# A change to a kernel

A Trainium2 kernel in raw Bass. Each change is traced through the code before it is run; then its result is given, and at the end why.

## The inputs

From the reference program:

~~~python
kernel_name = 'mk_xattn_ffn_d1_seqx_r4_ab06d1'
~~~

The reference program's inputs, by name, type and shape:

~~~text
x: float32 [4, 1024, 256]
ctx_1024: float32 [4, 64, 256]
mask_Bx1xSxS2_ik1: int32 [4, 1, 1024, 64]
L0_xattn_Wq: float32 [256, 256]
L0_xattn_bq: float32 [256]
L0_xattn_Wk: float32 [256, 16]
L0_xattn_bk: float32 [16]
L0_xattn_Wv: float32 [256, 16]
L0_xattn_bv: float32 [16]
L0_xattn_Wo: float32 [256, 256]
L0_xattn_bo: float32 [256]
L0_ffn_mix_kernel: float32 [3, 256]
L0_ffn_W1: float32 [9, 256, 64]
L0_ffn_b1: float32 [9, 64]
L0_ffn_W2: float32 [9, 64, 256]
L0_ffn_b2: float32 [9, 256]
L0_ffn_Wo1: float32 [256, 64]
L0_ffn_bo1: float32 [64]
L0_ffn_Wo2: float32 [64, 9]
L0_ffn_bo2: float32 [9]
L0_ffn_gamma: float32 [256]
L0_ffn_beta: float32 [256]
~~~

## The kernel

This version passes the check below. Parts that the changes do not touch are left out, as marked.

~~~python
from contextlib import ExitStack
import numpy as np
import concourse.bass as bass
from concourse import mybir
F32 = mybir.dt.float32
F32R = mybir.dt.float32r
BF16 = mybir.dt.bfloat16
I32 = mybir.dt.int32
ALU = mybir.AluOpType
ACT = mybir.ActivationFunctionType
AX = mybir.AxisListType
P = 128
B, S, D = 4, 1024, 256
SK = 64
H, DK = 16, 16
NPATH, DM = 9, 64
CH = 512
# ... lines 18 to 46 stand in the diff
        for k in range(NT):
            at = C_BC + P * (m * NT + k)
            c[:, at:at + P] = r == 32 * k + 8 * m + np.arange(P)[None, :] // DK
    c[:, C_VM:C_VM + 32] = r // 64 == np.arange(32)[None, :] // DK
    c[:, C_IO:C_IO + NPATH] = np.arange(NPATH) - NPATH
    return c
def layer_program(nc, x, ctx, mask, Wq, bq, Wk, bk, Wv, bv, Wo, bo, mixk, W1, b1, W2, b2,
                  Wo1, bo1, Wo2, bo2, gamma, beta, consts, out):
    with ExitStack() as stack:
        def sb(name, shape, dt=F32):
            return stack.enter_context(nc.sbuf_tensor(name, shape, dt))
        def sem(name):
# ... lines 59 to 65 stand in the diff
        wo = sb("wo", [P, KD, D])
        wo2 = sb("wo2", [P, NPATH])
        wk = sb("wk", [P, KD, DK])
        wk8 = sb("wk8", [P, KD, P])
        wv = sb("wv", [P, KD, DK])
        bqs = sb("bqs", [P, KD])
        bks = sb("bks", [P, 1])
        bvs = sb("bvs", [P, DK])
        bos, gms, bts = sb("bos", [P, D]), sb("gms", [P, D]), sb("bts", [P, D])
        b1s = sb("b1s", [P, NM])
        bo2s = sb("bo2s", [P, NPATH])
        mks = sb("mks", [P, 3, KD])
# ... lines 78 to 90 stand in the diff
                    sb(f"va{n}", [P, NT]), sb(f"vb{n}", [P, NT]), sb(f"ve{n}", [P, NT]), sb(f"rs{n}", [P, NT]))
# ... lines 92 to 107 stand in the diff
        rD = sb("rD", [P, P])
        osb = sb("osb", [P, KD, CH])
# ... lines 110 to 112 left out
        xm = sb("xm", [P, KD, CH])
        xmh, xml = sb("xmh", [P, KD, S], F32R), sb("xml", [P, KD, S], F32R)
# ... lines 115 to 126 stand in the diff
        gidx = sb("gidx", [P, NT])
        oh = sb("oh", [P, NT, NPATH + 1], BF16)
        x1b = sb("x1b", [P, NT, D])
        xh2f = sb("xh2f", [P, NT, D])
# ... lines 131 to 146 stand in the diff
        s_ln1v, s_ln1r, s_ln1b, s_ln1 = sem("ln1_var"), sem("ln1_rstd"), sem("ln1_bias"), sem("ln1_done")
        s_ln2s, s_ln2h, s_ln2p = sem("ln2_stats"), sem("ln2_halves"), sem("ln2_var_parts")
        s_ln2v, s_ln2r, s_ln2 = sem("ln2_var"), sem("ln2_rstd"), sem("ln2_done")
        s_ln3s, s_ln3h, s_ln3p = sem("ln3_stats"), sem("ln3_halves"), sem("ln3_var_parts")
# ... lines 151 to 162 stand in the diff
        s_wo, s_x1 = sem("wo_in_psum"), sem("x1_done")
        s_x2p, s_x2T = sem("x2T_in_psum"), sem("x2T_copied")
# ... lines 165 to 175 left out
        def at(b, per_row, n):
            return b * per_row + n
# ... lines 178 to 185 stand in the diff
            return vec.rearrange("(o n) -> o n", o=1).broadcast_to([parts, n])
        NFA, NFV, NU = NM, NM + 3, 2 * NM + 3
# ... lines 188 to 196 left out
        class Usual(Path):
            uses = ["h0", "h4", "h1", "gate", "h2", "h3", "rep0", "rep1", "rep2", "rep3", "rep4", "w2a", "w2b"]
            by_act = [u in ("h4", "h0", "h1", "h2", "h3") for u in uses]
            first = 1
# ... lines 201 to 215 left out
        class Last(Path):
            uses = ["h4", "h0", "h1", "gate", "h2", "h3", "rep0", "rep1", "rep2", "rep3", "rep4", "w2a", "w2b"]
            banks = {"h4": 4, "h0": 0, "h1": 1, "h2": 2, "h3": 3, "gate": 5, "rep0": 0, "rep1": 1, "rep2": 2, "rep3": 3,
                     "rep4": 4, "w2a": 5, "w2b": 0}
            first = 0
# ... lines 221 to 223 left out
            def bank(self, j, use):
                return self.banks[use]
            def h(self, m, rows=slice(0, P)):
                return e[rows, m, :]
# ... lines 228 to 236 stand in the diff
        last_y = xin[:, 1]
        def rows_of(m):
            return P if m < 4 else DM + NPATH
        block = stack.enter_context(nc.Block())
        @block.sync
# ... lines 242 to 264 stand in the diff
                sp.dma_start(xin[:, j], xr[:, b + 1, j]).then_inc(s_x[j], 16)
                sp.wait_ge(s_mb, at(b, NJ, j + 1))
                sp.dma_start(min_[:, j], mr[:, b + 1, j]).then_inc(s_m[j], 16)
            def store(b, j):
                sp.wait_ge(s_yo, 1 + at(b, NJ, j + 1))
# ... lines 270 to 286 stand in the diff
                for c in range(KD):
                    load(w1_32[:, c, 0:NPATH * DM].rearrange("p (n m) -> p n m", n=NPATH),
                         W1[:, c * P:(c + 1) * P, :].rearrange("n p m -> p n m"), s_wf)
                load(w1_32[:, :, NPATH * DM:], Wo1.rearrange("(c p) m -> p c m", p=P), s_wf)
                load(w2_32[:, 0:4, :], W2[0:8].rearrange("(t a) m d -> (a m) t d", a=2), s_wf)
# ... lines 292 to 294 left out
                load(b1s[:, 0:4], b1[0:8].rearrange("(t a) m -> (a m) t", a=2), s_wf)
                load(b1s[0:DM, 4:5], b1[8].rearrange("(m o) -> m o", o=1), s_wf)
                load(b1s[DM:, 4:5], bo1.rearrange("(m o) -> m o", o=1), s_wf)
                load(bo2s[:, :], row_broadcast(bo2, NPATH), s_wf)
# ... lines 299 to 311 stand in the diff
            row(B - 1, True, False)
            store(B - 1, 0)
            for half in range(2):
                sp.wait_ge(s_lyo, half + 1)
                h = slice(2 * half, 2 * half + 2)
                sp.dma_start(outr[:, B - 1, 1, h], last_y[:, h, :]).then_inc(s_out[1], 16)
            sp.wait_ge(s_out[0], 16 * B)
            sp.wait_ge(s_out[1], 16 + 16 * (B - 1) + 32)
        @block.tensor
        def _(pe):
# ... lines 322 to 325 left out
            def third_pass(out_, lhs, rhs):
                for k in range(KD):
                    mm = nc.tensor.matmul(out_, lhs(k), rhs(k), start=False, stop=(k == KD - 1))
                return mm
            def context_transposed():
                pe.wait_ge(s_ident, 16)
                pe.wait_ge(s_ctx, 16)
                for b in range(B):
                    for k in range(KD):
                        i = (k * B + b) * SK
                        mm = nc.tensor.transpose(ps[:, 3, i:i + SK], ctx_in[:, b, k * P:(k + 1) * P], ident[0:SK, 0:SK])
                mm.then_inc(s_setup_pe, 1)
            def keys():
                pe.wait_ge(s_setup_v, 2)
                pe.wait_ge(s_wk, 16 * WK_LOADS)
                for k in range(KD):
                    mm = nc.tensor.matmul(ps[:, 4, 0:B * SK].rearrange("p (b s) -> p b s", b=B), wk8[:, k, :],
                                          ctxT[:, k, :, 0, :], start=(k == 0), stop=(k == KD - 1))
                mm.then_inc(s_setup_pe, 1)
            def values():
                for b in range(B):
                    for k in range(KD):
                        mm = nc.tensor.matmul(ps[:, 1, b * DK:(b + 1) * DK], ctxT[:, k, b, :, :], wv[:, k, :],
                                              start=(k == 0), stop=(k == KD - 1))
                mm.then_inc(s_setup_pe, 1)
            def t1(b, j, bank):
# ... lines 352 to 362 stand in the diff
                    for k in range(NT):
                        mm = nc.tensor.transpose(ps[:, bank + c, k * P:(k + 1) * P], xh1[:, k, c * P:(c + 1) * P], ident)
                    mm.then_inc(s_xTp, 1)
            def wq(b, j, bank):
                pe.wait_ge(s_xTl, at(b, NJ, j + 1))
                for m in range(KD):
                    ms = slice(m * P, (m + 1) * P)
                    two_pass(ps[:, bank + m, :], (lambda k: wqh[:, k, ms], lambda k: wql[:, k, ms]), lambda k: xTh[:, k, :])
# ... lines 371 to 422 stand in the diff
                    pe.wait_ge(s_e, at(b, NJ * 4, j * 4 + 2 * half + 2))
                    for p in range(4):
                        mm = nc.tensor.matmul(ps[32 * p:32 * p + 32, half, :], vd[:, :], e[:, 4 * half + p, :],
                                              start=True, stop=True)
                mm.then_inc(s_o, 1)
                for p in range(NPAIR):
                    for k in range(NT):
                        mm = nc.tensor.matmul(ps[32 * k:32 * k + 32, 2, 0:P], cst[:, C_E + 32 * p:C_E + 32 * p + 32],
                                              e[:, p, k * P:(k + 1) * P], start=(p == 0), stop=(p == NPAIR - 1))
                mm.then_inc(s_dn, 1)
            def spread(b, j):
                pe.wait_ge(s_rd, at(b, NJ, j + 1))
                for c in range(KD):
                    for k in range(NT):
                        w = C_BC + (c * NT + k) * P
                        mm = nc.tensor.matmul(ps[:, 4 + c, k * P:(k + 1) * P], cst[:, w:w + P], rD[:, :],
                                              start=True, stop=True)
                mm.then_inc(s_bc, 1)
            def project_out(b, j, tiles):
# ... lines 442 to 444 left out
                for k in tiles:
                    for c in range(KD):
                        mm = nc.tensor.matmul(ps[:, k // 2, (k % 2) * D:(k % 2 + 1) * D], osb[:, c, k * P:(k + 1) * P],
                                              wo[:, c, :], start=(c == 0), stop=(c == KD - 1))
                mm.then_inc(s_wo, 1)
            def t2(b, j, front):
# ... lines 451 to 453 left out
                for c in range(KD):
                    for k in range(NT):
                        mm = nc.tensor.transpose(ps[:, c, k * P:(k + 1) * P], xh2[:, j, k, c * P:(c + 1) * P], ident)
# ... lines 457 to 487 left out
            def gate(b, j, L=usual):
                o = take_slot(b, j, "gate", L)
                pe.wait_ge(L.s_fa, L.read_by_act(b, j, L.tanh))
                for k in range(NT):
                    mm = nc.tensor.matmul(o[:, k * NPATH:(k + 1) * NPATH], thT[DM:, k * P:(k + 1) * P],
                                          wo2[DM:, :], start=True, stop=True)
                mm.then_inc(L.s_f, 1)
            def rep(b, j, m, L=usual):
# ... lines 496 to 498 left out
                for k in range(NT):
                    ks = slice(k * P, (k + 1) * P)
                    for a in range(2):
# ... lines 502 to 510 stand in the diff
                if k % 2 == 0 and terms == "hi":
                    take_slot(b, j, ("w2a", "w2b")[k // 2], L)
                o = ps[:, L.bank(j, ("w2a", "w2b")[k // 2]), (k % 2) * D:(k % 2 + 1) * D]
                ks = slice(k * P, (k + 1) * P)
                for m in range(NM):
                    r = rows_of(m)
                    if terms == "hi":
                        if k == 0:
                            pe.wait_ge(L.s_hh, L.count(b, j, NM, m + 1))
                        nc.tensor.matmul(o, L.hi(m, r)[:, ks], w2h[0:r, m, :], start=(m == 0), stop=False)
                        nc.tensor.matmul(o, L.hi(m, r)[:, ks], w2l[0:r, m, :], start=False, stop=False)
                    else:
                        if k == 0:
                            pe.wait_ge(L.s_hl, L.first + L.count(b, j, NM, m + 1))
                        mm = nc.tensor.matmul(o, L.lo(m, r)[:, ks], w2h[0:r, m, :], start=False, stop=(m == NM - 1))
                if k % 2 == 1 and terms == "lo":
                    mm.then_inc(L.s_f, 1)
# ... lines 528 to 531 left out
            def step(n, front, f, after):
# ... lines 533 to 541 stand in the diff
                    w1(*f, 1)
# ... lines 543 to 585 left out
                if after and f:
# ... lines 587 to 597 stand in the diff
            step((0, 0), (0, 1), None, (1, 0))
# ... lines 599 to 629 left out
        def _(act):
            def load(dst, src, s):
                act.dma_start(dst, src).then_inc(s, 16)
# ... lines 633 to 639 left out
            def wq_high():
                act.wait_ge(s_wq, 32)
                nc.scalar.activation(wqh[:, :, :], wq32, ACT.Copy).then_inc(s_wqh, 1)
            def split_ffn_weights():
                act.wait_ge(s_wf, 16 * WF_LOADS)
                nc.scalar.activation(w1h[:, :, :], w1_32, ACT.Copy).then_inc(s_w1h, 1)
# ... lines 646 to 671 stand in the diff
                    act.wait_ge(s_st, at(b, NJ * NPAIR, j * NPAIR + 2 * i + 2))
                    bank = 2 + 2 * (i % 2)
                    nc.scalar.activation(e[:, 2 * i:2 * i + 2, :], ps[:, bank:bank + 2, :], ACT.Exp).then_inc(s_e, 1)
            def pv_copy(b, j):
                act.wait_ge(s_o, at(b, NJ, j + 1))
                act.wait_ge(s_wo, at(b, 2 * NJ, 2 * j))
                nc.scalar.activation(osb[:, :, :], ps[:, 0:2, :], ACT.Copy).then_inc(s_osb, 1)
            def copy_t2(b, j):
                act.wait_ge(s_xm, at(b, NJ * KD, 0))
                for c in range(KD):
                    act.wait_ge(s_x2p, at(b, NJ * KD, j * KD + c + 1))
                    nc.scalar.activation(x2T[:, c, 1 + j * CH:1 + (j + 1) * CH], ps[:, c, :], ACT.Copy).then_inc(s_x2T, 1)
            def layernorm1_apply(b, j):
                act.wait_ge(s_xTp, at(b, NJ * KD, j * KD))
                act.wait_ge(s_ln1b, at(b, NJ, j + 1))
                for k in range(NT):
                    a = nc.scalar.activation(xh1[:, k, :], xin[:, j, k, :], ACT.Identity,
                                             bias=ln1[5][:, k:k + 1], scale=ln1[7][:, k:k + 1])
# ... lines 690 to 698 left out
            def hidden(b, j, m, L=usual):
# ... lines 700 to 709 left out
                else:
                    nc.scalar.activation(L.h(m), ps[:, bank, :], ACT.Identity, bias=b1s[:, m:m + 1]).then_inc(L.s_fa, 1)
            def keep_xh2(b, j):
                act.wait_ge(s_yg, 1 + at(b, NJ, j))
                nc.scalar.activation(xh2f[:, :, :], xh2[:, j], ACT.Copy).then_inc(s_xh2f, 1)
            def selected_hi(b, j, m, L=usual):
                act.wait_ge(L.s_fv, L.read_by_dve(b, j, m + 2))
                r = rows_of(m)
                nc.scalar.activation(L.hi(m, r), L.selected(m, r), ACT.Copy).then_inc(L.s_hh, 1)
            def step(n, front, f, after):
                if n:
                    softmax_exp(*n)
# ... lines 722 to 728 stand in the diff
                if n and not front:
# ... lines 730 to 754 left out
                if n and not front:
                    mixed_hi(n[0], 0, CH - 1)
                if after and f:
                    copies_t1(*after, 0)
            act.wait_ge(s_init, 1)
# ... lines 760 to 766 stand in the diff
            act.wait_ge(s_w1l, 1)
            act.wait_ge(s_w2l, 1)
            act.wait_ge(s_ones, 1)
            with act.Fori(1, B - 1) as r:
# ... lines 771 to 795 left out
        def _(dve):
# ... lines 797 to 801 left out
            def transposed_context_copied():
# ... lines 803 to 805 left out
                ins.then_inc(s_setup_v, 1)
            def key_weights_repeated():
                dve.wait_ge(s_wk, 16 * WK_LOADS)
                v.tensor_copy(wk8[:, :, :].rearrange("p c (h d) -> p c h d", h=8),
                              wk[:, :, :].rearrange("p c (h d) -> p c h d", h=1).broadcast_to([P, KD, 8, DK])).then_inc(s_setup_v, 1)
            def keys():
# ... lines 812 to 835 stand in the diff
            def ffn_weights_lo():
                dve.wait_ge(s_w1h, 1)
                v.tensor_tensor(w1l[:, :, :], w1_32, w1h[:, :, :].bitcast(F32), ALU.subtract).then_inc(s_w1l, 1)
# ... lines 839 to 841 left out
                v.tensor_tensor(w2l[0:r, 4, :], w2_32[0:r, 4, :], w2h[0:r, 4, :].bitcast(F32),
                                ALU.subtract).then_inc(s_w2l, 1)
                dve.wait_ge(s_w2l, 1)
                v.memset(hs[DM:, 4, :], 1.0).then_inc(s_ones, 1)
# ... lines 846 to 864 left out
            def variance(ln, sems, count, stats_count, sign=1.0):
                st, su, dm, mu, va, vb, ve, _ = ln
# ... lines 867 to 885 left out
            def layernorm1_stats(b, j):
# ... lines 887 to 891 left out
                v.tensor_scalar(mb[:, :, :, :], min_[:, j].rearrange("p k (a s) -> p k a s", a=1).broadcast_to([P, NT, 2, SK]),
                                0, MASKED, ALU.is_equal, ALU.mult).then_inc(s_mb, 1)
            def x_lo(b, j, bank):
                dve.wait_ge(s_qp, at(b, NJ * KD, j * KD))
                for c in range(KD):
# ... lines 897 to 922 stand in the diff
            def attn_normalise(b, j):
                dve.wait_ge(s_bc, at(b, NJ, j + 1))
                dve.wait_ge(s_osb, at(b, NJ, j + 1))
                v.tensor_tensor(osb[:, :, :], osb[:, :, :], ps[:, 4:6, :], ALU.mult).then_inc(s_oT, 1)
            def x1_stats(b, j, half):
# ... lines 928 to 931 left out
                v.tensor_tensor(x1[:, j, h, :], ps[:, half, :].rearrange("p (k d) -> p k d", d=D), x1[:, j, h, :],
                                ALU.add).then_inc(s_x1, 1)
# ... lines 934 to 1000 left out
            def residual(b, j, half, L=usual):
# ... lines 1002 to 1008 left out
                v.tensor_tensor(x, x, ps[:, L.bank(j, use), :].rearrange("p (k d) -> p k d", d=D), ALU.add).then_inc(L.s_fv, 1)
# ... lines 1010 to 1018 left out
            def step(n, front, f, after):
# ... lines 1020 to 1027 stand in the diff
                    early_mix(n[0])
                if f:
# ... lines 1030 to 1041 left out
                if f:
# ... lines 1043 to 1049 left out
                    if front:
                        take_max(*front, 2, banks)
                    if n:
# ... lines 1053 to 1068 stand in the diff
                if f:
                    residual(*f, 0)
# ... lines 1071 to 1083 left out
                if n and n[1] == NJ - 1 and front:
                    if not f:
                        dve.wait_ge(s_wf, 16 * WF_LOADS)
                    mix(n[0], 0)
# ... lines 1088 to 1098 stand in the diff
            values()
            step(None, (0, 0), None, (0, 1))
# ... lines 1101 to 1142 left out
            last_finish(B - 1, 1)
        @block.gpsimd
# ... lines 1145 to 1175 stand in the diff
                                cst[:, C_VM:C_VM + 32].rearrange("p (h d) -> p h d", h=2), ALU.mult).then_inc(s_km, 1)
# ... lines 1177 to 1179 left out
            def rstd1(b, j):
# ... lines 1181 to 1183 left out
                g.tensor_tensor(ln1[5][:, :], ln1[3][:, :], ln1[7][:, :], ALU.mult).then_inc(s_ln1b, 1)
# ... lines 1185 to 1212 left out
            def step(n, front, f, after):
# ... lines 1214 to 1230 left out
                if f:
# ... lines 1232 to 1241 stand in the diff
            pool.wait_ge(s_wf, 16 * WF_LOADS)
            step((0, 1), (1, 0), None, (1, 1))
            with pool.Fori(1, B - 1) as r:
# ... lines 1245 to 1250 left out
            g.tensor_tensor(x1[:, 1], x1[:, 1], bts[:, :].rearrange("p (k d) -> p k d", k=1).broadcast_to([P, NT, D]),
                            ALU.add).then_inc(s_lx1b, 1)
# ... lines 1253 to 1273 left out
~~~

## The check

Each version is built for the chip and then run in the instruction-level simulator with its race detector on. The run must end, and the outputs must be finite and agree with the reference within bounds. A version can fail by a data race, a semaphore race, a deadlock, NaN or inf, wrong values, a read of memory that it has not written, or a refusal by the build. The simulator fills memory that was never written with NaN and refuses most reads of bytes that still belong to an earlier tile. The race detector takes semaphore waits and drains, with what follows from them, as order. Queue order serves between TensorE's matmuls and transposes, except in the row-tile case below; on another engine it does not order a compute instruction's write after an earlier compute instruction's read, whatever the distance. It also counts as data races, when nothing orders them, two engines on one PSUM bank and 32-partition quadrant, reads included; two matmuls from different row tiles of one tiling mode into one bank and quadrant; and two Pool instructions in which different Q7 cores both read or both write the same 16 partitions, the cores being counted from each operand's start partition. A wait on an engine's compute instruction covers its earlier compute instructions. Most reads of SBUF or PSUM bytes last written under another tensor's name are refused, padding included.

## Change 1, to the kernel above

~~~diff
--- before.py
+++ after.py
@@ -18,29 +18,37 @@
 NJ = S // CH
 NT = CH // P
 KD = D // P
-NQ = 4
 NPAIR = H // 2
 NM = 5
 EPS = 1e-5
 MASKED = -float(2.0 ** 100)
 C_ID = 0
-C_D4 = C_ID + P
-C_IDK = C_D4 + 4 * SK
-C_SEL = C_IDK + 4 * SK
-C_E = C_SEL + NQ * 4 * SK
+C_IB = C_ID + P
+C_D4 = C_IB + P // 2
+C_D2 = C_D4 + 4 * SK
+C_MI = C_D2 + 2 * SK
+C_SM = C_MI + CH // 2
+C_E = C_SM + 2 * P // 2
 C_BC = C_E + NPAIR * 32
 C_VM = C_BC + KD * NT * P
 C_IO = C_VM + 32
 C_N = C_IO + NPATH
+def as_bf16(ones, word=0x3F80):
+    return np.where(ones, word, 0).astype(np.uint16).view(np.float32)
+def max_column(h):
+    return h % 8 // 4 * 8 + h // 8 * 4 + h % 4
 def constants():
     c = np.zeros((P, C_N), np.float32)
     r = np.arange(P)[:, None]
     hk = np.arange(4 * SK)[None, :]
     c[:, C_ID:C_ID + P] = np.eye(P)
+    c[:, C_IB:C_IB + P // 2] = as_bf16(np.eye(P))
     c[:, C_D4:C_D4 + 4 * SK] = (r % 64) // DK == hk // SK
-    c[:, C_IDK:C_IDK + 4 * SK] = r % 64 == hk % SK
-    for q in range(NQ):
-        c[:, C_SEL + q * 4 * SK:C_SEL + (q + 1) * 4 * SK] = (r % 64 < 32) & (r % 16 == 4 * q + hk // SK)
+    c[:, C_D2:C_D2 + 2 * SK] = (r % 32) // DK == hk[:, :2 * SK] // SK
+    c[:, C_MI:C_MI + CH // 2] = as_bf16(r % SK == np.arange(CH)[None, :] % SK)
+    for t in range(2):
+        head = 8 * t + 2 * (r // 32) + np.arange(2 * SK)[None, :] // SK
+        c[:, C_SM + t * SK:C_SM + (t + 1) * SK] = as_bf16(r % 16 == max_column(head), 0xBF80)
     for p in range(NPAIR):
         c[:, C_E + 32 * p:C_E + 32 * p + 32] = np.arange(32)[None, :] % 16 == 2 * p + r // 64
     for m in range(KD):
@@ -59,7 +67,6 @@
             return stack.enter_context(nc.semaphore(name))
         stack.enter_context(nc.allow_non_contiguous_dma("biases, one value per partition"))
         cst = sb("cst", [P, C_N])
-        ident_b = sb("ident_b", [P, P], BF16)
         wqh, wql = sb("wqh", [P, KD, D], F32R), sb("wql", [P, KD, D], F32R)
         w1h, w1l = sb("w1h", [P, KD, NM * P], F32R), sb("w1l", [P, KD, NM * P], F32R)
         w2h, w2l = sb("w2h", [P, NM, D], F32R), sb("w2l", [P, NM, D], F32R)
@@ -78,13 +85,10 @@
         tables = sb("tables", [P, 4])
         spare = sb("spare", [P, 4])
         halfneg = sb("halfneg", [P, NT])
-        khi = sb("khi", [P, B, SK], F32R)
-        klo = sb("klo", [P, B, SK])
         krep = sb("krep", [P, B, SK])
         vall = sb("vall", [P, B, DK])
-        kmh = sb("kmh", [P, 2, 4 * SK], F32R)
-        kml = sb("kml", [P, 2, 4 * SK], F32R)
-        kms = sb("kms", [P, NQ, 4 * SK], F32R)
+        kmx = sb("kmx", [P, 4 * SK], F32R)
+        kst = sb("kst", [P, 2 * SK])
         vd = sb("vd", [P, 2 * DK])
         def ln_buffers(n):
             return (sb(f"st{n}", [P, NT, 2, 3]), sb(f"su{n}", [P, NT, 3]), sb(f"dm{n}", [P, NT]), sb(f"mu{n}", [P, NT]),
@@ -92,16 +96,17 @@
         xin = sb("xin", [P, NJ, NT, D])
         min_ = sb("min_", [P, NJ, NT, SK], I32)
         mb = sb("mb", [P, NT, 2, SK], BF16)
-        mT = sb("mT", [P, CH])
+        mT = sb("mT", [P, NJ, CH], BF16)
         ln1 = ln_buffers("1")
         ln2 = ln_buffers("2")
         ln3 = ln_buffers("3")
         xh1 = sb("xh1", [P, NT, D])
         xTh, xTl = sb("xTh", [P, KD, CH], F32R), sb("xTl", [P, KD, CH], F32R)
-        qh = sb("qh", [P, NQ, CH], F32R)
-        ql = sb("ql", [P, NQ, CH], F32R)
+        q = sb("q", [P, KD, CH])
+        qr = sb("qr", [P, KD, CH], F32R)
         mx = sb("mx", [P, NT, H])
-        nm = sb("nm", [P, NT, 2 * H], F32R)
+        nm = sb("nm", [P, NT, 4, 2 * H], BF16)
+        nmT = sb("nmT", [P, CH], BF16)
         e = sb("e", [P, NPAIR, CH])
         ctx_in = e[0:SK, 0:2, :].rearrange("p a (b d) -> p (a b) d", d=D)
         ctxT = e[:, 2:4, :].rearrange("p c (b a s) -> p c b a s", b=B, a=2)
@@ -115,12 +120,12 @@
         hs = sb("hs", [P, NM, CH])
         h4s = sb("h4s", [P, CH])
         hmh, hml = sb("hmh", [P, NM, CH], F32R), sb("hml", [P, NM, CH], F32R)
+        lhh, lhl = sb("lhh", [P, NM - 1, CH], F32R), sb("lhl", [P, NM - 1, CH], F32R)
         wq32 = h4s[:, :].rearrange("p (c n) -> p c n", c=KD)
         hs_flat = hs[:, :, :].rearrange("p m t -> p (m t)")
         w1_32 = hs_flat[:, 0:KD * NM * P].rearrange("p (c n) -> p c n", c=KD)
         w2_32 = hs_flat[:, KD * NM * P:KD * NM * P + NM * D].rearrange("p (m n) -> p m n", m=NM)
         thT = sb("thT", [P, CH])
-        nmT = thT[0:32, :]
         gs = sb("gs", [P, NT, NPATH])
         gmax = sb("gmax", [P, NT])
         cand = sb("cand", [P, NT, NPATH])
@@ -131,16 +136,19 @@
         y = sb("y", [P, NT, D])
         ps = stack.enter_context(nc.psum_tensor("ps", [P, 8, CH], F32))
         ident = cst[:, C_ID:C_ID + P]
-        ps_b = ps[:, 2, 0:CH // 2].bitcast(BF16)
+        ident_b = cst[:, C_IB:C_IB + P // 2].bitcast(BF16)
+        mask_ident = cst[:, C_MI:C_MI + CH // 2].bitcast(BF16)
+        max_rows = cst[:, C_SM:C_SM + 2 * SK].bitcast(BF16)
+        def bf16_bank(bank):
+            return ps[:, bank, 0:CH // 2].bitcast(BF16)
         s_ident, s_rows, s_cst = sem("identity_loaded"), sem("score_constants_loaded"), sem("other_constants_loaded")
         s_ctx, s_wk, s_wq = sem("context_loaded"), sem("key_value_weights_loaded"), sem("wq_loaded")
         s_wo_in, s_wf = sem("wo_loaded"), sem("ffn_weights_loaded")
         s_x = [sem(f"x_loaded{j}") for j in range(NJ)]
         s_m = [sem(f"mask_loaded{j}") for j in range(NJ)]
-        s_init, s_kc = sem("memsets_done"), sem("constant_rows_placed")
+        s_init = sem("memsets_done")
         s_wqh, s_wql, s_w1h, s_w1l = sem("wq_hi"), sem("wq_lo"), sem("w1_hi"), sem("w1_lo")
         s_w2h, s_w2l, s_ones = sem("w2_hi"), sem("w2_lo"), sem("b2_selector_ones")
-        s_id = sem("identity_in_bf16")
         s_setup_pe, s_setup_v = sem("setup_products"), sem("setup_copies")
         s_km = sem("score_operands_built")
         s_ln1s, s_ln1h, s_ln1p = sem("ln1_stats"), sem("ln1_halves"), sem("ln1_var_parts")
@@ -151,12 +159,11 @@
         s_ln3v, s_ln3r, s_ln3 = sem("ln3_var"), sem("ln3_rstd"), sem("ln3_done")
         s_mb, s_xb = sem("mask_bias"), sem("x_plus_bo")
         s_mTp, s_mT = sem("maskT_in_psum"), sem("maskT_copied")
-        s_mrow = sem("mask_rows_placed")
         s_xTp, s_xTh, s_xTl = sem("xT_in_psum"), sem("xT_hi"), sem("xT_lo")
-        s_qp, s_qh, s_ql = sem("q_in_psum"), sem("q_hi"), sem("q_lo")
+        s_qp, s_q, s_qr = sem("q_in_psum"), sem("q_copied"), sem("q_rounded")
         s_sn, s_mx = sem("scores_for_max"), sem("max_taken")
         s_nmh, s_nm = sem("negmax_hi"), sem("negmax_split")
-        s_nTp, s_nT, s_nrow = sem("negmaxT_in_psum"), sem("negmaxT_copied"), sem("negmax_rows_placed")
+        s_nTp, s_nT = sem("negmaxT_in_psum"), sem("negmaxT_copied")
         s_st, s_e = sem("scoresT_in_psum"), sem("exp_done")
         s_o, s_dn, s_osb = sem("pv_in_psum"), sem("denominators_in_psum"), sem("pv_copied")
         s_rd, s_bc, s_oT = sem("denominators_inverted"), sem("inverse_spread"), sem("attn_normalised")
@@ -178,8 +185,10 @@
         xr = x.rearrange("b (j k p) d -> p b j k d", p=P, k=NT)
         outr = out.rearrange("b (j k p) d -> p b j k d", p=P, k=NT)
         mr = mask.rearrange("b o (j k p) s -> p (b o) j k s", p=P, k=NT)
-        def halves(par):
-            return (slice(0, 64), slice(64, 128)) if par == 0 else (slice(64, 128), slice(0, 64))
+        def quarter(g):
+            return slice(32 * g, 32 * g + 32)
+        def half_rows(a):
+            return slice(64 * a, 64 * a + 64)
         def banks_for_max(n, f):
             return (6, 2) if n and not f else (2, 4)
         def row_broadcast(vec, n, parts=P):
@@ -228,9 +237,9 @@
             def selected(self, m, r):
                 return e[0:r, m, :] if m < 4 else e[0:r, 5, :]
             def hi(self, m, r):
-                return qh[0:r, m, :] if m < 4 else xTh[0:r, 0, :]
+                return lhh[0:r, m, :] if m < 4 else xTh[0:r, 0, :]
             def lo(self, m, r):
-                return ql[0:r, m, :] if m < 4 else xTl[0:r, 0, :]
+                return lhl[0:r, m, :] if m < 4 else xTl[0:r, 0, :]
             def x(self, k):
                 return xh2[:, 1, k, :]
         usual, last = Usual(s_f, s_fa, s_fv, s_hh, s_hl), Last(s_lf, s_lfa, s_lfv, s_lhh, s_lhl)
@@ -242,23 +251,10 @@
         def _(sp):
             def load(dst, src, s):
                 sp.dma_start(dst, src).then_inc(s, 16)
-            load(ident, consts[:, C_ID:C_ID + P], s_ident)
+            load(cst[:, C_ID:C_D4], consts[:, C_ID:C_D4], s_ident)
             load(xin[:, 0], xr[:, 0, 0], s_x[0])
             load(min_[:, 0], mr[:, 0, 0], s_m[0])
             load(cst[:, C_D4:C_E], consts[:, C_D4:C_E], s_rows)
-            def twice(rows):
-                return rows.rearrange("p (o t) -> p o t", o=1).broadcast_to([rows.shape[0], 2, CH])
-            def place_mask(b, j):
-                sp.wait_ge(s_st, at(b, NJ * NPAIR, j * NPAIR))
-                sp.wait_ge(s_mT, at(b, NJ, j + 1))
-                for par in range(2):
-                    _, mrow = halves(par)
-                    sp.dma_start(qh[mrow, par::2, :].bitcast(F32), twice(mT[mrow, :])).then_inc(s_mrow, 16)
-            def place_maxima(b, j):
-                sp.wait_ge(s_nT, at(b, NJ, j + 1))
-                for par in range(2):
-                    r0 = halves(par)[1].start
-                    sp.dma_start(ql[r0:r0 + 32, par::2, :].bitcast(F32), twice(nmT)).then_inc(s_nrow, 16)
             def next_inputs(b, j):
                 sp.wait_ge(s_ln1, at(b, NJ, j + 1))
                 sp.wait_ge(s_xb, at(b, NJ, j + 1))
@@ -270,17 +266,10 @@
                 sp.dma_start(outr[:, b, j], y[:, :, :]).then_inc(s_out[j], 16)
             def row(r, feed_forward, more):
                 for j in range(NJ):
-                    front = (r, 1) if j == 0 else (r + 1, 0)
-                    if more and not feed_forward:
-                        next_inputs(r, j)
-                    if j == 0 or more:
-                        place_mask(*front)
-                    if more and feed_forward:
+                    if more:
                         next_inputs(r, j)
                     if not feed_forward and j == 0:
                         load_ffn_weights()
-                    if j == 0 or more:
-                        place_maxima(*front)
                     if feed_forward:
                         store(r - 1, j)
             def load_ffn_weights():
@@ -299,13 +288,11 @@
                 load(mks[:, :, :], mixk.rearrange("t (c p) -> p t c", p=P), s_wf)
                 load(gms[:, :], row_broadcast(gamma, D), s_wf)
                 load(bts[:, :], row_broadcast(beta, D), s_wf)
-            place_mask(0, 0)
             load(xin[:, 1], xr[:, 0, 1], s_x[1])
             load(min_[:, 1], mr[:, 0, 1], s_m[1])
             load(cst[:, C_E:], consts[:, C_E:], s_cst)
             load(bos[:, :], row_broadcast(bo, D), s_wo_in)
             load(wo[:, :, :], Wo.rearrange("(c p) n -> p c n", p=P), s_wo_in)
-            place_maxima(0, 0)
             row(0, False, True)
             with sp.Fori(1, B - 1) as r:
                 row(r, True, True)
@@ -352,11 +339,12 @@
                 pe.wait_ge(s_mb, at(b, NJ, j + 1))
                 pe.wait_ge(s_mx, at(b, NJ * NT, j * NT))
                 for k in range(NT):
-                    mm = nc.tensor.transpose(ps_b[:, k * P:(k + 1) * P], mb[:, k, :, :], ident_b[:, :])
+                    mm = nc.tensor.transpose(bf16_bank(2)[:, k * P:(k + 1) * P], mb[:, k, :, :], ident_b)
                 mm.then_inc(s_mTp, 1)
                 pe.wait_ge(s_ln1, at(b, NJ, j + 1))
                 pe.wait_ge(s_nT, at(b, NJ, j))
-                pe.wait_ge(s_ql, at(b, NJ, j))
+                pe.wait_ge(s_q, at(b, NJ * KD, j * KD))
+                pe.wait_ge(s_qr, at(b, NJ, j))
                 for c in range(KD):
                     if bank == 0:
                         pe.wait_ge(s_x2T, at(b, NJ * KD, (j - 2) * KD + c + 1))
@@ -371,52 +359,61 @@
                     third_pass(ps[:, bank + m, :], lambda k: wqh[:, k, ms], lambda k: xTl[:, k, :]).then_inc(s_qp, 1)
             def scores_for_max(b, j, k, banks):
                 if k == 0:
-                    pe.wait_ge(s_qh, at(b, NJ, j + 1))
-                    pe.wait_ge(s_mrow, at(b, 32 * NJ, 32 * (j + 1)))
-                    pe.wait_ge(s_km, at(b, 3, 2))
+                    pe.wait_ge(s_qr, at(b, NJ, j + 1))
+                    pe.wait_ge(s_km, at(b, 3, 1))
                     pe.wait_ge(s_mT, at(b, NJ, j + 1))
                 if banks[k % 2] == 2 and k < 2:
                     pe.wait_ge(s_rd, at(b, NJ, j))
                 if banks[k % 2] == 4 and k < 2:
                     pe.wait_ge(s_oT, at(b, NJ, j))
                 if banks[k % 2] == 6 and k < 2:
-                    pe.wait_ge(s_ql, at(b, NJ, j + 1))
+                    pe.wait_ge(s_q, at(b, NJ * KD, (j + 1) * KD))
                 if k >= 2:
                     pe.wait_ge(s_mx, at(b, NJ * NT, j * NT + k - 1))
-                for q in range(NQ):
-                    bank = banks[k % 2] + q // 2
-                    mm = nc.tensor.matmul(ps[:, bank, (q % 2) * 256:(q % 2 + 1) * 256],
-                                          qh[:, q, k * P:(k + 1) * P], kmh[:, q % 2, :],
-                                          start=True, stop=True)
+                ks = slice(k * P, (k + 1) * P)
+                bank = banks[k % 2]
+                for a in range(2):
+                    r = half_rows(a)
+                    nc.tensor.matmul(ps[:, bank + a, :], mT[r, j, ks], mask_ident[r, :], start=True, stop=False)
+                for m in range(KD):
+                    for a in range(2):
+                        r = half_rows(a)
+                        mm = nc.tensor.matmul(ps[:, bank + a, m * 256:(m + 1) * 256], qr[r, m, ks], kmx[r, :],
+                                              start=False, stop=(m == KD - 1))
                 mm.then_inc(s_sn, 1)
             def negmax_transposed(b, j, bank, n):
                 pe.wait_ge(s_nm, at(b, NJ, j + 1))
                 if n:
-                    pe.wait_ge(s_ql, at(b, NJ, j + 1))
+                    pe.wait_ge(s_q, at(b, NJ * KD, (j + 1) * KD))
                 if bank == 0 and n:
                     pe.wait_ge(s_x1, at(b, 2 * NJ, 2 * j))
                 for k in range(NT):
-                    mm = nc.tensor.transpose(ps[0:32, bank, k * P:(k + 1) * P], nm[:, k, :].bitcast(F32), ident)
+                    mm = nc.tensor.transpose(bf16_bank(bank)[:, k * P:(k + 1) * P], nm[:, k, :, :], ident_b)
                 mm.then_inc(s_nTp, 1)
-            def scores_transposed(b, j, front):
-                if front:
-                    pe.wait_ge(s_mT, at(b, NJ, j + 2))
-                pe.wait_ge(s_ql, at(b, NJ, j + 1))
-                pe.wait_ge(s_nrow, at(b, 32 * NJ, 32 * (j + 1)))
-                pe.wait_ge(s_mx, at(b, NJ * NT, (j + 1) * NT))
-                for p in range(NPAIR):
-                    q, c = p // 2, slice((p % 2) * P, (p % 2 + 1) * P)
-                    bank = 2 + p % 4
-                    if p >= 4 and p % 2 == 0:
-                        pe.wait_ge(s_e, at(b, NJ * 4, j * 4 + p // 2 - 1))
-                    nc.tensor.matmul(ps[:, bank, :], kmh[:, q % 2, c], qh[:, q, :], start=True, stop=False)
-                    nc.tensor.matmul(ps[:, bank, :], kml[:, q % 2, c], qh[:, q, :], start=False, stop=False)
-                    nc.tensor.matmul(ps[:, bank, :], kms[:, q, c], ql[:, q, :],
+            def scores_transposed(b, j, t, front):
+                if t == 0:
+                    if front:
+                        pe.wait_ge(s_mT, at(b, NJ, j + 2))
+                    pe.wait_ge(s_q, at(b, NJ * KD, (j + 1) * KD))
+                    pe.wait_ge(s_km, at(b, 3, 2))
+                    pe.wait_ge(s_mx, at(b, NJ * NT, (j + 1) * NT))
+                for g in range(4):
+                    if t and g % 2 == 0:
+                        pe.wait_ge(s_e, at(b, NJ * 4, j * 4 + g // 2 + 1))
+                    nc.tensor.matmul(ps[:, 2 + g, :], kst[quarter(g), :], q[quarter(g), t, :], start=True, stop=False)
+                for g in (0, 2, 1, 3):
+                    r = half_rows(g // 2)
+                    nc.tensor.matmul(ps[:, 2 + g, :], mask_ident[r, 0:P], mT[r, j, :], start=False, stop=False)
+                if t == 0:
+                    pe.wait_ge(s_nT, at(b, NJ, j + 1))
+                for g in range(4):
+                    nc.tensor.matmul(ps[:, 2 + g, :], max_rows[quarter(g), t * P:(t + 1) * P], nmT[quarter(g), :],
                                      start=False, stop=True).then_inc(s_st, 1)
             def pv(b, j, front, f):
                 pe.wait_ge(s_km, at(b, 3, 3))
                 if front and f:
-                    pe.wait_ge(s_ql, at(b, NJ, j + 2))
+                    pe.wait_ge(s_q, at(b, NJ * KD, (j + 2) * KD))
+                    pe.wait_ge(s_qr, at(b, NJ, j + 2))
                 else:
                     pe.wait_ge(s_x2T, at(b, NJ * KD, j * KD))
                 for half in range(2):
@@ -502,9 +499,9 @@
                         p = 2 * m + a
                         if p < NPATH:
                             sel = oh[:, k, p:p + 1].broadcast_to([P, DM])
-                            mm = nc.tensor.matmul(o[a * DM:(a + 1) * DM, ks], sel, ident_b[:, :], start=True, stop=True)
+                            mm = nc.tensor.matmul(o[a * DM:(a + 1) * DM, ks], sel, ident_b, start=True, stop=True)
                         else:
-                            mm = nc.tensor.matmul(o[DM:DM + NPATH, ks], oh[:, k, 0:NPATH], ident_b[:, :],
+                            mm = nc.tensor.matmul(o[DM:DM + NPATH, ks], oh[:, k, 0:NPATH], ident_b,
                                                   start=True, stop=True)
                 mm.then_inc(L.s_f, 1)
             def w2_product(b, j, k, terms, L=usual):
@@ -533,9 +530,11 @@
                 banks = banks_for_max(n, f)
                 fb = 0 if f else 6
                 if n:
-                    scores_transposed(*n, front)
+                    scores_transposed(*n, 0, front)
                 if front:
                     wq(*front, fb)
+                if n:
+                    scores_transposed(*n, 1, front)
                 if f:
                     w1(*f, 0)
                     w1(*f, 4)
@@ -587,11 +586,11 @@
                     t1(*after, 0)
             context_transposed()
             keys()
-            pe.wait_ge(s_id, 1)
             t1(0, 0, 6)
             values()
             pe.wait_ge(s_wqh, 1)
             pe.wait_ge(s_wql, 1)
+            pe.wait_ge(s_rows, 16)
             step(None, (0, 0), None, (0, 1))
             pe.wait_ge(s_cst, 16)
             pe.wait_ge(s_wo_in, 32)
@@ -646,26 +645,24 @@
                 nc.scalar.activation(w2h[:, 0:4, :], w2_32[:, 0:4, :], ACT.Copy)
                 r = DM + NPATH
                 nc.scalar.activation(w2h[0:r, 4, :], w2_32[0:r, 4, :], ACT.Copy).then_inc(s_w2h, 1)
-            def copies_t1(b, j, bank):
+            def copies_t1(b, j, bank, first=False):
                 act.wait_ge(s_mTp, at(b, NJ, j + 1))
-                act.wait_ge(s_mrow, at(b, 32 * NJ, 32 * j))
-                nc.scalar.activation(mT[:, :], ps_b, ACT.Copy).then_inc(s_mT, 1)
+                if not first:
+                    act.wait_ge(s_st, at(b, NJ * NPAIR, (j - 1) * NPAIR))
+                nc.scalar.activation(mT[:, j, :], bf16_bank(2), ACT.Copy).then_inc(s_mT, 1)
                 act.wait_ge(s_qp, at(b, NJ * KD, j * KD))
                 for c in range(KD):
                     act.wait_ge(s_xTp, at(b, NJ * KD, j * KD + c + 1))
                     nc.scalar.activation(xTh[:, c, :], ps[:, bank + c, :], ACT.Copy).then_inc(s_xTh, 1)
-            def q_hi(b, j, bank):
+            def q_copy(b, j, bank):
                 act.wait_ge(s_st, at(b, NJ * NPAIR, j * NPAIR))
                 for m in range(KD):
                     act.wait_ge(s_qp, at(b, NJ * KD, j * KD + m + 1))
-                    for par in range(2):
-                        r, _ = halves(par)
-                        a = nc.scalar.activation(qh[r, 2 * m + par, :], ps[r, bank + m, :], ACT.Identity, bias=bqs[r, m:m + 1])
-                a.then_inc(s_qh, 1)
+                    nc.scalar.activation(q[:, m, :], ps[:, bank + m, :], ACT.Identity, bias=bqs[:, m:m + 1]).then_inc(s_q, 1)
             def maxima(b, j, bank):
                 act.wait_ge(s_nTp, at(b, NJ, j + 1))
-                act.wait_ge(s_nrow, at(b, 32 * NJ, 32 * j))
-                nc.scalar.activation(nmT, ps[0:32, bank, :], ACT.Copy).then_inc(s_nT, 1)
+                act.wait_ge(s_st, at(b, NJ * NPAIR, j * NPAIR))
+                nc.scalar.activation(nmT[:, :], bf16_bank(bank), ACT.Copy).then_inc(s_nT, 1)
             def softmax_exp(b, j):
                 act.wait_ge(s_dn, at(b, NJ, j))
                 for i in range(4):
@@ -722,7 +719,7 @@
                 if f and f[1] == 0:
                     mixed_hi(*f)
                 if front:
-                    q_hi(*front, 0 if f else 6)
+                    q_copy(*front, 0 if f else 6)
                 if f:
                     hidden(*f, 0)
                     hidden(*f, 4)
@@ -760,7 +757,7 @@
             nc.scalar.activation(tables[:, :], halfneg[:, :], ACT.Exp)
             wq_high()
             layernorm1_apply(0, 0)
-            copies_t1(0, 0, 6)
+            copies_t1(0, 0, 6, True)
             step(None, (0, 0), None, (0, 1))
             step((0, 0), (0, 1), None, (1, 0))
             step((0, 1), (1, 0), None, (1, 1))
@@ -812,24 +809,11 @@
                 dve.wait_ge(s_setup_pe, 2)
                 v.tensor_scalar(krep[:, :, :], ps[:, 4, 0:B * SK].rearrange("p (b s) -> p b s", b=B), bks[:, 0:1],
                                 float(DK) ** -0.5, ALU.add, ALU.mult).then_inc(s_setup_v, 1)
-                dve.wait_ge(s_setup_v, 3)
-                v.tensor_copy(khi[:, :, :], krep[:, :, :]).then_inc(s_setup_v, 1)
-                dve.wait_ge(s_setup_v, 4)
-                v.tensor_tensor(klo[:, :, :], krep[:, :, :], khi[:, :, :].bitcast(F32), ALU.subtract).then_inc(s_setup_v, 1)
             def values():
                 dve.wait_ge(s_setup_pe, 3)
                 v.tensor_tensor(vall[:, :, :], ps[:, 1, 0:B * DK].rearrange("p (b d) -> p b d", b=B),
                                 bvs[:, :].rearrange("p (b d) -> p b d", b=1).broadcast_to([P, B, DK]),
                                 ALU.add).then_inc(s_setup_v, 1)
-            def constant_rows():
-                dve.wait_ge(s_rows, 16)
-                for q in range(NQ):
-                    _, m = halves(q % 2)
-                    v.tensor_copy(kms[m, q, :], cst[m, C_SEL + q * 256:C_SEL + (q + 1) * 256])
-                for par in range(2):
-                    _, m = halves(par)
-                    a = v.tensor_copy(kmh[m, par, :], cst[m, C_IDK:C_IDK + 256])
-                a.then_inc(s_kc, 1)
             def wq_lo():
                 dve.wait_ge(s_wqh, 1)
                 v.tensor_tensor(wql[:, :, :], wq32, wqh[:, :, :].bitcast(F32), ALU.subtract).then_inc(s_wql, 1)
@@ -897,26 +881,23 @@
                     dve.wait_ge(s_xTh, at(b, NJ * KD, j * KD + c + 1))
                     a = v.tensor_tensor(xTl[:, c, :], ps[:, bank + c, :], xTh[:, c, :].bitcast(F32), ALU.subtract)
                 a.then_inc(s_xTl, 1)
-            def q_lo(b, j, bank):
-                dve.wait_ge(s_qh, at(b, NJ, j + 1))
+            def q_round(b, j):
                 for m in range(KD):
-                    for par in range(2):
-                        r, _ = halves(par)
-                        a = v.scalar_tensor_tensor(out=ql[r, 2 * m + par, :], in0=ps[r, bank + m, :], scalar=bqs[r, m:m + 1],
-                                                   in1=qh[r, 2 * m + par, :].bitcast(F32), op0=ALU.add, op1=ALU.subtract)
-                a.then_inc(s_ql, 1)
+                    dve.wait_ge(s_q, at(b, NJ * KD, j * KD + m + 1))
+                    a = v.tensor_copy(qr[:, m, :], q[:, m, :])
+                a.then_inc(s_qr, 1)
             def take_max(b, j, k, banks):
                 dve.wait_ge(s_sn, at(b, NJ * NT, j * NT + k + 1))
                 bank = banks[k % 2]
                 v.tensor_reduce(mx[:, k, :].rearrange("p (a h) -> p a h", a=2),
                                 ps[:, bank:bank + 2, :].rearrange("p a (h s) -> p a h s", s=SK),
                                 AX.X, ALU.max).then_inc(s_mx, 1)
-            def negate_max(b, j):
+            def split_max(b, j):
                 dve.wait_ge(s_mx, at(b, NJ * NT, (j + 1) * NT))
-                v.tensor_scalar(nm[:, :, 0:H], mx[:, :, :], -1.0, None, ALU.mult).then_inc(s_nmh, 1)
+                maxima = mx[:, :, :].rearrange("p k (r h) -> p k r h", r=1).broadcast_to([P, NT, 4, H])
+                v.tensor_copy(nm[:, :, :, 0:H], maxima).then_inc(s_nmh, 1)
                 dve.wait_ge(s_nmh, at(b, NJ, j + 1))
-                v.scalar_tensor_tensor(out=nm[:, :, H:2 * H], in0=mx[:, :, :], scalar=-1.0,
-                                       in1=nm[:, :, 0:H].bitcast(F32), op0=ALU.mult, op1=ALU.subtract).then_inc(s_nm, 1)
+                v.tensor_tensor(nm[:, :, :, H:2 * H], maxima, nm[:, :, :, 0:H], ALU.subtract).then_inc(s_nm, 1)
             def invert(b, j):
                 dve.wait_ge(s_dn, at(b, NJ, j + 1))
                 v.reciprocal(rD[:, :], ps[:, 2, 0:P]).then_inc(s_rd, 1)
@@ -1020,8 +1001,8 @@
                 banks = banks_for_max(n, f)
                 if after and not f:
                     layernorm1_stats(*after)
-                if front and n:
-                    q_lo(*front, 0 if f else 6)
+                if front:
+                    q_round(*front)
                 if f and f[1] == 0:
                     mix(f[0], 1)
                 if n and not front:
@@ -1053,16 +1034,14 @@
                         x1_stats(*n, 0)
                     if front:
                         take_max(*front, 3, banks)
-                        negate_max(*front)
+                        split_max(*front)
                 else:
                     if front:
                         take_max(*front, 2, banks)
                         take_max(*front, 3, banks)
-                        negate_max(*front)
+                        split_max(*front)
                     if n:
                         x1_stats(*n, 0)
-                if front and not n:
-                    q_lo(*front, 6)
                 if n:
                     x1_stats(*n, 1)
                     layernorm2_apply(*n, f)
@@ -1088,11 +1067,8 @@
                     mixed_lo(n[0], 0)
             transposed_context_copied()
             layernorm1_stats(0, 0)
-            dve.wait_ge(s_ident, 16)
-            v.tensor_copy(ident_b[:, :], ident).then_inc(s_id, 1)
             memsets()
             key_weights_repeated()
-            constant_rows()
             keys()
             wq_lo()
             x_lo(0, 0, 6)
@@ -1145,31 +1121,18 @@
         def _(pool):
             g = nc.gpsimd
             g.memset(halfneg[:, :], -0.5).then_inc(s_init, 1)
-            g.memset(kml[:, :, :].bitcast(F32), 0.0)
-            g.memset(ql[:, :, :].bitcast(F32), 0.0).then_inc(s_init, 1)
             g.memset(spare[:, 0:1], 0.0).then_inc(s_yg, 1)
             g.memset(spare[:, 1:2], 0.0).then_inc(s_yo, 1)
             g.memset(spare[:, 2:3], 0.0).then_inc(s_out[1], 16)
             g.memset(spare[:, 3:4], 0.0).then_inc(s_hl, 1)
             def operands(b):
                 pool.wait_ge(s_st, at(b, NJ * NPAIR, 0))
-                def keys(src, rows):
-                    k = src[rows, bass.ds(b, 1), :]
-                    return k.broadcast_to([64, 4, SK])
-                def d4(rows):
-                    return cst[rows, C_D4:C_D4 + 256].rearrange("p (h s) -> p h s", h=4)
-                def to(dst, rows, i):
-                    return dst[rows, i, :].rearrange("p (h s) -> p h s", h=4)
-                for par in range(2):
-                    r, _ = halves(par)
-                    g.tensor_tensor(to(kmh, r, par), keys(khi[:, :, :].bitcast(F32), r), d4(r), ALU.mult)
-                    g.tensor_tensor(to(kml, r, par), keys(klo, r), d4(r), ALU.mult)
-                    for q in (par, par + 2):
-                        a = g.tensor_tensor(to(kms, r, q), keys(khi[:, :, :].bitcast(F32), r), d4(r), ALU.mult)
-                    a.then_inc(s_km, 1)
-                    pool.wait_ge(s_km, at(b, 3, par + 1))
+                g.tensor_tensor(kmx[:, :].rearrange("p (h s) -> p h s", h=4), krep[:, bass.ds(b, 1), :].broadcast_to([P, 4, SK]),
+                                cst[:, C_D4:C_D4 + 4 * SK].rearrange("p (h s) -> p h s", h=4), ALU.mult).then_inc(s_km, 1)
+                g.tensor_tensor(kst[:, :].rearrange("p (h s) -> p h s", h=2), krep[:, bass.ds(b, 1), :].broadcast_to([P, 2, SK]),
+                                cst[:, C_D2:C_D2 + 2 * SK].rearrange("p (h s) -> p h s", h=2), ALU.mult).then_inc(s_km, 1)
             def value_operand(b):
-                pool.wait_ge(s_setup_v, 6)
+                pool.wait_ge(s_setup_v, 4)
                 pool.wait_ge(s_cst, 16)
                 pool.wait_ge(s_dn, at(b, NJ, 0))
                 g.tensor_tensor(vd[:, :].rearrange("p (h d) -> p h d", h=2), vall[:, bass.ds(b, 1), :].broadcast_to([P, 2, DK]),
@@ -1232,10 +1195,10 @@
                     rstd(ln3, s_ln3v, s_ln3r, at(f[0], NJ, f[1] + 1))
                 if f:
                     finish(*f)
-            pool.wait_ge(s_init, 2)
+            pool.wait_ge(s_init, 1)
             rstd1(0, 0)
-            pool.wait_ge(s_setup_v, 5)
-            pool.wait_ge(s_kc, 1)
+            pool.wait_ge(s_setup_v, 3)
+            pool.wait_ge(s_rows, 16)
             step(None, (0, 0), None, (0, 1))
             pool.wait_ge(s_wo_in, 32)
             step((0, 0), (0, 1), None, (1, 0))
~~~

### Trace

1. Hunks in order, without judgement.
- Constants: adds `C_IB`, `C_D2`, `C_MI`, `C_SM`; drops `C_IDK`, `C_SEL`; adds `as_bf16`, `max_column`.
- Buffers: drops `ident_b`, `khi`, `klo`, `kmh`, `kml`, `kms`, `qh`, `ql`; adds `kmx`, `kst`, `q`, `qr`, `nmT`, `lhh`, `lhl`; `mT` gains two slots, and `nm` becomes bf16 with four copies.
- Semaphores: drops `s_kc`, `s_id`, `s_mrow`, `s_nrow`; `s_qh`/`s_ql` become `s_q`/`s_qr`.
- SP: drops both placements; the identity load widens to `C_ID:C_D4`.
- PE: row-tiled `scores_for_max` and `scores_transposed` (t = 0, 1), bf16 max transpose, changed waits.
- ACT: `copies_t1`, `q_copy`, `maxima`. DVE: `q_round`, `split_max`. Pool: `operands`, setup counts 3 and 4.

2. Constant sizes. `as_bf16(np.eye(P))` gives 64 words in the 64 of `C_IB`; `C_MI` holds 512 bf16 in 256 words; each t of `C_SM` holds 128 bf16 in 64 words, two making 128. The words 0x3F80 and 0xBF80 are +1 and -1. `max_rows` has 256 columns, so `t * P:(t + 1) * P` stays inside.

3. Are they loaded before use? `ident_b` lies in words 128..191, inside `C_ID:C_D4` = 0..192, and PE waits `s_ident` in `context_transposed`. `C_D4`, `C_D2`, `C_MI` and `C_SM` lie in the `s_rows` load; PE and Pool each gained a wait `s_rows, 16` before their first step. All are read through `cst`.

4. Head numbering. In `scores_for_max`, half a of chunk m with column group hh is head 8m+4a+hh, and `take_max` puts it in column 8a+4m+hh. `max_column(8m+4a+hh)` = 8a+4m+hh. For head 13 (m=1, a=1, hh=1) both give 13; for head 6, both give 10. In the transposed scores bank 2+g of pass t holds heads 8t+2g and 8t+2g+1, which is pair 4t+g. `softmax_exp` copies banks 2,3 then 4,5 to pairs 2i, 2i+1. These agree.

5. Maxima. `nm[:, k, :, :]` is 4 x 32 columns; its transpose gives four 32-row copies with hi in rows 0..15 and lo in 16..31. `r % 16 == max_column(head)` picks both with -1. The pair carries only about 16 bits, but one shift serves numerator and denominator. For a fully masked row, score plus -2^100 is -2^100, hi is exactly -2^100, lo is 0, and the sum is 0. Finite.

6. Do different row tiles of one mode meet in a bank? `scores_for_max` sends half a only to `bank + a`. `scores_transposed` sends 32-row tile g only to bank 2+g, and the 64-row mask tile `g // 2` to that bank; the 32-row and 64-row tiles there overlap in rows and are of different modes. Bank 3 does see half 1 for max and half 0 for the transposed mask. Between them stand `s_mx` before t = 0, and in the other direction `s_rd`, which follows `pv` and all exps. Ordered by semaphores. The PSUM page in the Trainium skill names a collision for different row tiles of one tiling mode, which this layout avoids.

7. Accumulation. In `scores_for_max` the mask matmul with `start=True` covers all 512 columns, then two 256-column products add. In the transposed form `kst` starts with 512 columns, and mask and maxima add. One start per bank, so no group clears another's bits.

8. PSUM reuse across t. At t=1, g=0 waits `s_e` for the exp of banks 2,3 and g=2 for that of banks 4,5. Deadlock? t=0 raises `s_st` by 4, enough for exps i=0 and i=1; `wq(front)` lies between but waits only on the transposed input. ACT does `softmax_exp(n)` before `q_copy(front)`, whose `s_st` wait needs t=1, which needs only those exps. No cycle.

9. WAR on `q`: `q_copy` of unit F waits `s_st` at 8F, so the matmuls of F-1 are over; those waited on all `s_mx` of F-1, which DVE raised after `q_round(F-1)`. `qr` is rewritten after DVE waited `s_sn` for all four k of F-1. `nm` is rewritten after `s_sn` of F, which PE raises after the transpose of F-1. `nmT` waits `s_st` at 8F.

10. `mT[:, j]` for F waits `s_st` at 8(F-1), so both readers of F-2 are done; F=0 skips a negative value, F=1 waits on 0. RAW: `scores_for_max` waits `s_mT` at F+1, and `scores_transposed` follows on the same queue.

11. Max transpose now writes 128 partitions rather than 32. Its bank argument is left out. PE has already waited `s_qr` of this unit, hence its `s_q`, so a q bank is free; for bank 0 the `s_x1` wait covers full-partition use.

12. Pool. `kmx` and `kst` start at partition 0, so each core keeps its own partitions. `krep` is ready at `s_setup_v` 3 (context, key weights, keys); `vall` is the fourth. `s_km` per row is 1, 2, 3, matching the waits 1, 2, 3. Reuse waits on `s_st` at 16b, after the last row's reads.

13. SP. Without the placements, `load_ffn_weights` follows `next_inputs(0, 0)` and can start earlier. It writes `hs`; no printed earlier user of `hs` appears, but `memsets` is left out. `wq32` sits in `h4s`, apart.

14. `lhh`/`lhl` replace the old scratch for rows m < 4, written by the last path before its reads. SBUF: additions of about 30.2 KB against removals of 29.4 KB plus 2.8 KB from `cst`, so it shrinks. `split_max` uses three free dims; `qr` and `kmx` are rounded by their writers.

15. Nothing found fails. The riskiest new access is the 32-row and 64-row tiles accumulating in one bank, closed by their different modes and, within each mode, by the tile-to-bank assignment `2 + g`. What remains open is the earlier weight load and the omitted bank of the max transpose. A pass is forecast.

Verdict before the run: it passes the check (chance of passing: 74 in 100).

### Result

The version failed with a data race.

~~~text
PsumBankConflict: PSUM bank conflict (core 0): PE WRITE(ps) and the earlier Activation READ(ps) both use PSUM bank 0, partitions 0-31, and nothing orders them: the earlier instruction is Activation instruction #62 and engine PE is only synchronized with Activation instructions through #61.
Prior Instruction I-2512 : ACT Activation wait:S[x2T_in_psum]>=3 out=[dt.float32@x2T_set+513:[[2052, 128], [1, 512]]] in=[dt.float32@ps_set:[[4096, 128], [1, 512]], 0, 1, 0] func=ActivationFunctionType.Copy  update:S[x2T_copied]++1
Current Instruction I-661 :  PE Matmult wait:S[xT_lo]>=R[PE_tmp_627] out=[dt.float32@ps_set:[[4096, 128], [1, 512]]] in=[dt.float32r@xTh_set:[[1024, 128], [1, 512]], dt.float32r@wqh_set:[[512, 128], [1, 128]]] start_tensor_calc=True stop_tensor_calc=False tile_size=(128, 128) tile_position=(0, 0) 
~~~

## Trying a fix

The later instruction is PE's first `wq` matmul, waiting on `xT_lo`, into bank 0. The earlier one is ACT's `copy_t2` with `x2T_in_psum` >= 3, so b=0, j=1, c=0, reading bank 0. The register wait puts the matmul in the loop: unit (1,1), the first `wq` at `fb` = 0. Its `t1` likely ran at bank 6 in the step without `f`, so the `s_x2T` wait under `bank == 0` was skipped. Formerly all of `scores_transposed` preceded `wq`; its `s_e` waits covered ACT's earlier `copy_t2`. The change moved `wq(*front, fb)` before t=1, whose `s_e` wait comes too late. A repair needs both copies of unit F-2: `s_x2T` >= 4b + 2(j-1), here 4. Putting it in `wq` keeps the new interleaving.

~~~diff
--- before.py
+++ after.py
@@ -354,4 +354,6 @@
             def wq(b, j, bank):
                 pe.wait_ge(s_xTl, at(b, NJ, j + 1))
+                if bank == 0:
+                    pe.wait_ge(s_x2T, at(b, NJ * KD, (j - 1) * KD))
                 for m in range(KD):
                     ms = slice(m * P, (m + 1) * P)
~~~

For unit (1,1) the count 4 covers c=0 and c=1 of `copy_t2(0, 1)`, hence banks 0 and 1. In later units `t1` at bank 0 already waits for the same copies, so the wait adds nothing there. No cycle appears: those copies precede `softmax_exp` in ACT's queue, and the old code waited for that before `wq`. The main risk is another hidden ordering loss, such as the omitted bank of the max transpose. Chance of passing: 80 in 100.

The patched version passed the check.

The run confirms that waiting for both copies of the earlier unit in `wq` removes the conflict; the patched version was not run on a chip. It cures the fault and keeps the split around `wq`. It is slightly wider than it must be: the products for `m = 0` write only bank 0, yet they also wait for the copy out of bank 1. That `t1(1, 1)` ran at bank 6 is a guess at left-out lines, though bank 0 is excluded. No other place shows.

## Why change 1 failed

The deciding rule stands in the check and in the Trainium skill's page on PSUM: two engines on one bank and 32-partition quadrant need a semaphore between them. That page gives a hardware error and wrong read data for such an overlap, so a chip is exposed too; not run there.

With all `s_e` waits of the unit now behind it, `wq` itself waits only on `s_xTl`, which leads through `s_xTh` to `copies_t1(1, 1)` and not to `copy_t2(0, 1)`. The message shows that no other wait of PE reached that copy either: PE is synchronized with ACT only through instruction #61, and the copy is #62.

The trace in hindsight. Step 8 holds as far as it goes but stops short. It noted that "`wq(front)` lies between but waits only on the transposed input" and used this only to rule out a deadlock. No step asked what the moved `s_e` waits had protected besides banks 2 to 5.

The printed code showed the question. `fb = 0 if f else 6` sends `wq` to bank 0; `copy_t2` reads `ps[:, c, :]`; `t1` guards that only for `bank == 0`; and the printed `t1(*after, 0)` stands under `if after and f`. The first loop trip, where f begins, needed its own hand run with (1,0), (1,1) and (0,0).

Step 15's forecast of a pass for the change falls with it. It named the max transpose's bank and the earlier weight load as the open points; the patched version passed with both untouched.

To carry over. When a change splits a block and moves another engine's completion waits past an instruction, check all memory that instruction touches, and in PSUM the whole bank and quadrant, for the other engine's reads and writes that those waits had covered. Where the bank choice switches, run the first trip by hand.
